# Scratch outputs and self-ordering of the per-edge select step in the gather phase of a two-layer gated GNN kernel

A Trainium2 kernel in raw Bass, reviewed for correctness before it was run.

## The reference

~~~python
import numpy as np
import jax
import jax.numpy as jnp
def _softmax(x, axis=-1):
    return jax.nn.softmax(x, axis=axis)
def _gelu(x):
    return jax.nn.gelu(x, approximate=True)
def _silu(x):
    return jax.nn.silu(x)
def _sigmoid(x):
    return jax.nn.sigmoid(x)
def _layernorm(x, axis=-1, eps=1e-05):
    m = jnp.mean(x, axis=axis, keepdims=True)
    v = jnp.var(x, axis=axis, keepdims=True)
    return (x - m) / jnp.sqrt(v + eps)
def _scatter_add(tgt, idx, src, axis=0):
    return tgt.at[idx].add(src)
def _segment_sum(src, seg, n):
    return jax.ops.segment_sum(src, seg, n)
kernel_name = 'mk_gnn_preln_d1_gnn_r8_a7d820'
def setup_inputs(seed: int=0):
    np.random.seed(seed)
    _w = jnp.asarray
    def _rec_inputs():
        import jax
        import jax.numpy as jnp
        _gk = jax.random.key(seed)
        x = 1.875e-06 + 0.1 * jax.random.normal(jax.random.fold_in(_gk, 1), (18750, 64), jnp.float32)
        _s = jax.random.randint(jax.random.fold_in(_gk, 2), (150000,), 0, 18750, jnp.int32)
        _d = jax.random.randint(jax.random.fold_in(_gk, 3), (150000,), 0, 18750, jnp.int32)
        _loop = jnp.arange(18750, dtype=jnp.int32)
        src = jnp.concatenate([_s, _d, _loop])
        dst = jnp.concatenate([_d, _s, _loop])
        _o = jnp.argsort(dst, stable=True)
        src = src[_o]
        dst = dst[_o]
        edge_weight1 = jax.random.uniform(jax.random.fold_in(_gk, 12), (318750, 1), jnp.float32, 0.0, 0.999998)
        return (x, src, dst, edge_weight1)
    x, src, dst, edge_weight1 = _rec_inputs()
    def _L0_gnn_setup():
        import jax, jax.numpy as jnp
        import numpy as np
        GAMMA = -0.45
        ZETA = 1.05
        EPS_NOISE = 1e-07
        EPS_DEG = 1e-06
        N_NODES = 18750
        N_EDGES = 125000
        DIM = 64
        def _denoise_gcn_layer(x, row, col, noise, nbW, nbb, selfW, selfb, attW, attb):
            f1 = x[row]
            f2 = x[col]
            h1 = jax.nn.relu(f1 @ nbW + nbb)
            h2 = jax.nn.relu(f2 @ selfW + selfb)
            log_alpha = jnp.concatenate([h1, h2], axis=1) @ attW + attb
            u = jnp.clip(noise, EPS_NOISE, 1.0 - EPS_NOISE)
            gate = jax.nn.sigmoid(jnp.log(u) - jnp.log1p(-u) + log_alpha)
            mask = jnp.clip(gate * (ZETA - GAMMA) + GAMMA, 0.0, 1.0)[:, 0]
            rowsum = jax.ops.segment_sum(mask, row, num_segments=N_NODES) + EPS_DEG
            d_inv_sqrt = jnp.clip(rowsum ** (-0.5), 0.0, 10.0)
            vals = mask * d_inv_sqrt[row] * d_inv_sqrt[col]
            msg = vals[:, None] * f2
            return jax.ops.segment_sum(msg, row, num_segments=N_NODES)
        key = jax.random.key(seed)
        ks = jax.random.split(key, 16)
        features = jax.random.normal(ks[0], (N_NODES, DIM), dtype=jnp.float32) * 0.1
        row = jax.random.randint(ks[1], (N_EDGES,), 0, N_NODES, dtype=jnp.int32)
        col = jax.random.randint(ks[2], (N_EDGES,), 0, N_NODES, dtype=jnp.int32)
        noise0 = jax.random.uniform(ks[3], (N_EDGES, 1), dtype=jnp.float32)
        noise1 = jax.random.uniform(ks[4], (N_EDGES, 1), dtype=jnp.float32)
        s = 1.0 / np.sqrt(DIM)
        def lin(k, fan_in, fan_out):
            return jax.random.uniform(k, (fan_in, fan_out), jnp.float32, -s, s)
        params = {'nbW0': lin(ks[5], DIM, DIM), 'nbb0': jnp.zeros((DIM,), jnp.float32), 'selfW0': lin(ks[6], DIM, DIM), 'selfb0': jnp.zeros((DIM,), jnp.float32), 'attW0': lin(ks[7], 2 * DIM, 1), 'attb0': jnp.zeros((1,), jnp.float32), 'nbW1': lin(ks[8], DIM, DIM), 'nbb1': jnp.zeros((DIM,), jnp.float32), 'selfW1': lin(ks[9], DIM, DIM), 'selfb1': jnp.zeros((DIM,), jnp.float32), 'attW1': lin(ks[10], 2 * DIM, 1), 'attb1': jnp.zeros((1,), jnp.float32)}
        return dict(features=features, row=row, col=col, noise0=noise0, noise1=noise1, **params)
    _L0_gnn_all = _L0_gnn_setup()
    _L0_gnn_in = {k: v for k, v in _L0_gnn_all.items() if k in ('nbW0', 'nbb0', 'selfW0', 'selfb0', 'attW0', 'attb0', 'nbW1', 'nbb1', 'selfW1', 'selfb1', 'attW1', 'attb1')}
    del _L0_gnn_all
    return {'x': x, 'src': src, 'dst': dst, 'edge_weight1': edge_weight1, 'L0_gnn_nbW0': _L0_gnn_in['nbW0'], 'L0_gnn_nbb0': _L0_gnn_in['nbb0'], 'L0_gnn_selfW0': _L0_gnn_in['selfW0'], 'L0_gnn_selfb0': _L0_gnn_in['selfb0'], 'L0_gnn_attW0': _L0_gnn_in['attW0'], 'L0_gnn_attb0': _L0_gnn_in['attb0'], 'L0_gnn_nbW1': _L0_gnn_in['nbW1'], 'L0_gnn_nbb1': _L0_gnn_in['nbb1'], 'L0_gnn_selfW1': _L0_gnn_in['selfW1'], 'L0_gnn_selfb1': _L0_gnn_in['selfb1'], 'L0_gnn_attW1': _L0_gnn_in['attW1'], 'L0_gnn_attb1': _L0_gnn_in['attb1']}
def reference(x, src, dst, edge_weight1, L0_gnn_nbW0, L0_gnn_nbb0, L0_gnn_selfW0, L0_gnn_selfb0, L0_gnn_attW0, L0_gnn_attb0, L0_gnn_nbW1, L0_gnn_nbb1, L0_gnn_selfW1, L0_gnn_selfb1, L0_gnn_attW1, L0_gnn_attb1):
    import jax
    import jax.numpy as jnp
    def _L0_gnn_ref(features, row, col, noise0, noise1, nbW0, nbb0, selfW0, selfb0, attW0, attb0, nbW1, nbb1, selfW1, selfb1, attW1, attb1):
        import jax, jax.numpy as jnp
        import numpy as np
        GAMMA = -0.45
        ZETA = 1.05
        EPS_NOISE = 1e-07
        EPS_DEG = 1e-06
        N_NODES = 18750
        N_EDGES = 125000
        DIM = 64
        def _denoise_gcn_layer(x, row, col, noise, nbW, nbb, selfW, selfb, attW, attb):
            f1 = x[row]
            f2 = x[col]
            h1 = jax.nn.relu(f1 @ nbW + nbb)
            h2 = jax.nn.relu(f2 @ selfW + selfb)
            log_alpha = jnp.concatenate([h1, h2], axis=1) @ attW + attb
            u = jnp.clip(noise, EPS_NOISE, 1.0 - EPS_NOISE)
            gate = jax.nn.sigmoid(jnp.log(u) - jnp.log1p(-u) + log_alpha)
            mask = jnp.clip(gate * (ZETA - GAMMA) + GAMMA, 0.0, 1.0)[:, 0]
            rowsum = jax.ops.segment_sum(mask, row, num_segments=N_NODES) + EPS_DEG
            d_inv_sqrt = jnp.clip(rowsum ** (-0.5), 0.0, 10.0)
            vals = mask * d_inv_sqrt[row] * d_inv_sqrt[col]
            msg = vals[:, None] * f2
            return jax.ops.segment_sum(msg, row, num_segments=N_NODES)
        x0 = features
        x1 = _denoise_gcn_layer(x0, row, col, noise0, nbW0, nbb0, selfW0, selfb0, attW0, attb0)
        x2 = _denoise_gcn_layer(x1, row, col, noise1, nbW1, nbb1, selfW1, selfb1, attW1, attb1)
        return x0 + x1 + x2
    h = jnp.maximum(_layernorm(x, axis=-1), 0.0)
    x = x + _L0_gnn_ref(h, src, dst, edge_weight1, edge_weight1, L0_gnn_nbW0, L0_gnn_nbb0, L0_gnn_selfW0, L0_gnn_selfb0, L0_gnn_attW0, L0_gnn_attb0, L0_gnn_nbW1, L0_gnn_nbb1, L0_gnn_selfW1, L0_gnn_selfb1, L0_gnn_attW1, L0_gnn_attb1)
    return x
_drawn_inputs = setup_inputs
def setup_inputs(seed=0):
    import zlib
    import numpy as np
    out = dict(_drawn_inputs(seed))
    spreads = {'L0_gnn_nbb0': (0.0, 0.8),
     'L0_gnn_selfb0': (0.0, 0.8),
     'L0_gnn_nbb1': (0.0, 0.8),
     'L0_gnn_selfb1': (0.0, 0.8)}
    factors = {'L0_gnn_nbW0': 3.231,
     'L0_gnn_selfW0': 2.739,
     'L0_gnn_nbW1': 8.0,
     'L0_gnn_selfW1': 8.0,
     'L0_gnn_attW1': 8.0}
    for name, (base, spread) in spreads.items():
        noise = np.random.default_rng([zlib.crc32(name.encode()), seed]).standard_normal(out[name].shape)
        drawn = base * np.exp(spread * noise) if base else spread * noise
        out[name] = jnp.asarray(drawn.astype(out[name].dtype))
    for name, factor in factors.items():
        out[name] = (out[name] * factor).astype(out[name].dtype)
    return out
~~~

## The kernel before

This version failed with a data race:

~~~text
RaceCondition: Single-core race (core 0)
WRITE(Sw) without proper synchronization with prior op WRITE(Sw) which is DVE instruction #227, but this WRITE is only synchronized with DVE instructions through #226.
Prior Instruction I-1997 : DVE TensorScalarPtr out=[dt.float32@Sw_set:[[2048, 128], [1, 147]], dt.float32@ga_set:R[DVE_tmp_1995][[2496, 128], [1, 1]]] in=[dt.float32@iota_set:[[147, 128], [1, 147]], dt.float32@hif_set:R[DVE_tmp_1998][[2496, 128], [1, 1]], dt.float32@psG_set:[[3072, 128], [1, 147]]] op0=AluOpType.is_equal reverse0=False op1=AluOpType.mult reverse1=False apply_transpose=False is_tensor_scalar_addr=False is_scalar_tensor_tensor=True is_tensor_tensor_scan=False negate_second_output=False 
Current Instruction I-2073 : DVE TensorScalarPtr out=[dt.float32@Sw_set:[[2048, 128], [1, 147]], dt.float32@gb_set:R[DVE_tmp_2071][[2496, 128], [1, 1]]] in=[dt.float32@iota_set:[[147, 128], [1, 147]], dt.float32@chif_set:R[DVE_tmp_2074][[2496, 128], [1, 1]], dt.float32@psG_set+1536:[[3072, 128], [1, 147]]] op0=AluOpType.is_equal reverse0=False op1=AluOpType.mult reverse1=False apply_transpose=False is_tensor_scalar_addr=False is_scalar_tensor_tensor=True is_tensor_tensor_scan=False negate_second_output=False 
~~~

~~~python
import concourse.bass as bass
from concourse import mybir
from contextlib import ExitStack
N, D, E = 18750, 64, 318750
P = 128
HI = -(-N // P)
NP = P * HI
CH = 8
SE = CH * P
RJ = 3
RP = -(-E // (SE * RJ))
NS = RP * RJ
NC = NS * CH
RW = RJ * SE
EP = NS * SE
PAD_ROW = NP
TABLE_ROWS = NP + P
GAMMA, ZETA = -0.45, 1.05
EPS_NOISE, EPS_DEG, EPS_LN = 1e-7, 1e-6, 1e-5
PIECES = 7
PH = HI // PIECES
PW = PH * D
ZW = TABLE_ROWS * D // P // 8
GH = 3
NG = HI // GH
assert HI % PIECES == 0 and HI % GH == 0 and NG % 2 == 1 and NS % 2 == 0
def build(nc, x, src, dst, noise, params, out):
    f32, bf16, i32, u16 = mybir.dt.float32, mybir.dt.bfloat16, mybir.dt.int32, mybir.dt.uint16
    ALU, ACT, AX = mybir.AluOpType, mybir.ActivationFunctionType, mybir.AxisListType
    row_d = nc.dram_tensor("row_d", (EP,), u16).ap()
    rlo_d = nc.dram_tensor("rlo_d", (EP,), u16).ap()
    clo_d = nc.dram_tensor("clo_d", (EP,), u16).ap()
    acc_d = nc.dram_tensor("acc_d", (P, HI * D), f32).ap()
    y_d = [nc.dram_tensor(f"y_d{L}", (NP, D), f32).ap() for L in range(2)]
    tab_d = [[nc.dram_tensor(f"tab_d{L}_{k}", (TABLE_ROWS, D), f32).ap() for k in range(CH)] for L in range(2)]
    ctx = ExitStack()
    with ctx:
        def sb(name, shape, dt):
            return ctx.enter_context(nc.sbuf_tensor(name, shape, dt))
        def sem(name):
            return ctx.enter_context(nc.semaphore(name))
        cur = sb("cur", [P, HI * D], f32)
        work = sb("work", [P, HI * D], f32)
        rowf = sb("rowf", [P, NC], f32)
        lof = sb("lof", [P, NC], f32)
        hif = sb("hif", [P, NC], f32)
        chif = sb("chif", [P, NC], f32)
        coli = sb("coli", [P, NC], i32)
        logit = sb("logit", [P, NC], f32)
        ga = sb("ga", [P, NC], f32)
        gb = sb("gb", [P, NC], f32)
        ones_lo = sb("ones_lo", [P, 2, SE], bf16)
        lo_bc = sb("lo_bc", [P, 2, SE], u16)
        row_bc = sb("row_bc", [P, 2, SE], u16)
        Z = sb("Z", [P, CH * (P + HI)], f32)
        G = sb("G", [P, 2, CH, D], f32)
        Sw = sb("Sw", [P, 2, CH, P], f32)
        Mo = sb("Mo", [P, 2, CH, D], f32)
        zero = sb("zero", [P, ZW], f32)
        iota = sb("iota", [P, HI], f32)
        pid = sb("pid", [P, 1], f32)
        trash = sb("trash", [P, 1], f32)
        ident = sb("ident", [P, P], f32)
        earlier = sb("earlier", [P, P], f32)
        W = [sb(f"W{L}", [D, 2 * D], f32) for L in range(2)]
        bias = [sb(f"bias{L}", [P, 1], f32) for L in range(2)]
        att = [sb(f"att{L}", [P, 2], f32) for L in range(2)]
        attb = [sb(f"attb{L}", [P, 1], f32) for L in range(2)]
        ab = sb("ab", [P, HI, 2], f32)
        abs3 = sb("abs3", [P, 3, 2, HI], bf16)
        abr = sb("abr", [P, 2, HI], f32)
        st = sb("st", [P, 2, PH], f32)
        eps = sb("eps", [P, 2], f32)
        dinv = sb("dinv", [P, HI], f32)
        ridx = sb("ridx", [P, 2, CH], i32)
        cidx = sb("cidx", [P, 2, CH], i32)
        cnt = sb("cnt", [P, CH], f32)
        dtmp = sb("dtmp", [P, CH], f32)
        psG = ctx.enter_context(nc.psum_tensor("psG", [P, 6, 512], f32))
        psR = ctx.enter_context(nc.psum_tensor("psR", [P, 512], f32))
        OA = Z[:, 0:CH * P].rearrange("p (k n) -> p k n", k=CH)
        OB = Z[:, CH * P:CH * (P + HI)].rearrange("p (k n) -> p k n", k=CH)
        junk = Sw[:, 0:2, :, :].rearrange("p a k n -> p (a k n)")[:, 0:CH * HI].rearrange("p (k n) -> p k n", k=CH)
        junk2 = zero
        junk2 = sb("junk2", [P, CH, P], f32)
        Xs = Z[:, 1536:1536 + 2 * GH * D].rearrange("p (s n) -> p s n", s=2)
        X = [work, cur]
        Y = [cur, work]
        A = [work[0:RP, i * RW:(i + 1) * RW] for i in range(3)]
        B = [cur[0:RP, i * RW:(i + 1) * RW] for i in range(3)]
        U = [t[0:RP, 0:RW // 2].bitcast(u16) for t in (logit, ga, gb)]
        s_pad, s_const, s_w, s_x = sem("s_pad"), sem("s_const"), sem("s_w"), sem("s_x")
        s_row, s_col, s_nz = sem("s_row"), sem("s_col"), sem("s_nz")
        s_u16, s_scr = sem("s_u16"), sem("s_scr")
        s_split, s_tp, s_tpe = sem("s_split"), sem("s_tp"), sem("s_tpe")
        s_dve, s_v2a, s_a2v = sem("s_dve"), sem("s_v2a"), sem("s_a2v")
        s_acc, s_accd = sem("s_acc"), sem("s_accd")
        s_stg = sem("s_stg")
        s_T, s_hT, s_mm, s_rT, s_sm, s_ab = (sem(n) for n in ("s_T", "s_hT", "s_mm", "s_rT", "s_sm", "s_ab"))
        s_abs = sem("s_abs")
        s_lo = [sem("s_lo_r"), sem("s_lo_c")]
        s_oh = [sem("s_oh_r"), sem("s_oh_c")]
        s_g = [sem("s_g_r"), sem("s_g_c")]
        s_sel = [sem("s_sel_r"), sem("s_sel_c")]
        s_oab, s_acm, s_R = sem("s_oab"), sem("s_acm"), sem("s_R")
        s_y, s_yd = sem("s_y"), sem("s_yd")
        s_zero = sem("s_zero")
        s_rb = [sem("s_rb0"), sem("s_rb1")]
        s_cnt, s_idx, s_sw, s_pm, s_mo = (sem(n) for n in ("s_cnt", "s_idx", "s_sw", "s_pm", "s_mo"))
        s_gat = [sem("s_gat0"), sem("s_gat1")]
        s_tab = [sem(f"s_tab{k}") for k in range(CH)]
        s_tl = [sem("s_tl0"), sem("s_tl1")]
        s_add, s_piece, s_outd = sem("s_add"), sem("s_piece"), sem("s_outd")
        def wait(eng, semaphore, value):
            if not isinstance(value, int) or value > 0:
                eng.wait_ge(semaphore, value)
        def steps(eng, n, body):
            body(0)
            with eng.Fori(1, n - 1) as i:
                body(i)
            body(n - 1)
        def rows_dma(eng, dram, tile, width, total, semaphore):
            full = total // width
            cut = full // 16 * 16
            for a, b in ((0, cut), (cut, full)):
                eng.dma_start(tile[a:b, 0:width], dram[a * width:b * width].rearrange("(p f) -> p f", f=width)).then_inc(semaphore, 16)
            rest = total - full * width
            eng.dma_start(tile[full:full + 1, 0:rest], dram[full * width:total].rearrange("(p f) -> p f", p=1)).then_inc(semaphore, 16)
        xv = x.rearrange("n d -> (n d)")
        block = ctx.enter_context(nc.Block())
        @block.sync
        def _(sp):
            sp.wait_ge(s_pad, 1)
            rows_dma(sp, src, A[0].bitcast(i32), RW, E, s_row)
            sp.wait_ge(s_pad, 2)
            rows_dma(sp, dst, A[1].bitcast(i32), RW, E, s_col)
            sp.wait_ge(s_pad, 3)
            rows_dma(sp, noise.rearrange("e o -> (e o)"), A[2], RW, E, s_nz)
            for L, (nbW, nbb, selfW, selfb, attW, attbias) in enumerate(params):
                sp.dma_start(W[L][:, 0:D], nbW).then_inc(s_w, 16)
                sp.dma_start(W[L][:, D:2 * D], selfW).then_inc(s_w, 16)
                sp.dma_start(bias[L][0:D, :], nbb.rearrange("(d o) -> d o", o=1)).then_inc(s_w, 16)
                sp.dma_start(bias[L][D:P, :], selfb.rearrange("(d o) -> d o", o=1)).then_inc(s_w, 16)
                sp.wait_ge(s_pad, 4)
                sp.dma_start(att[L][0:D, 0:1], attW[0:D, :]).then_inc(s_w, 16)
                sp.dma_start(att[L][D:P, 1:2], attW[D:2 * D, :]).then_inc(s_w, 16)
                sp.dma_start(attb[L][:, :], attbias.rearrange("(a o) -> a o", o=1).to_broadcast([P, 1])).then_inc(s_w, 16)
            for n, d in enumerate((row_d, rlo_d, clo_d)):
                sp.wait_ge(s_u16, n + 1)
                sp.dma_start(d.rearrange("(p f) -> p f", p=RP), U[n]).then_inc(s_scr, 16)
            sp.wait_ge(s_split, 4)
            rows_dma(sp, xv, cur, HI * D, N * D, s_x)
            sp.wait_ge(s_acc, 1)
            sp.dma_start(acc_d, cur[:, :]).then_inc(s_accd, 16)
            sp.wait_ge(s_scr, 48)
            for L in range(2):
                base = L * NS
                def load_lo(i):
                    for t, d in enumerate((rlo_d, clo_d)):
                        wait(sp, s_oh[t], base + i)
                        sp.dma_start(lo_bc[:, t, :], d[bass.ds(i * SE, SE)].rearrange("(o f) -> o f", o=1).to_broadcast([P, SE])).then_inc(s_lo[t], 16)
                steps(sp, NS, load_lo)
                sp.wait_ge(s_y, L + 1)
                sp.dma_start(y_d[L].rearrange("(p f) d -> p (f d)", p=P), Y[L][:, :]).then_inc(s_yd, 16)
                def load_row(i):
                    for h in range(2):
                        wait(sp, s_sw, base + i * 2 + h - 1)
                        sp.dma_start(row_bc[:, h, :], row_d[bass.ds((i * 2 + h) * SE, SE)].rearrange("(o f) -> o f", o=1).to_broadcast([P, SE])).then_inc(s_rb[h], 16)
                steps(sp, NS // 2, load_row)
                for k in range(CH):
                    sp.wait_ge(s_tab[k], 16 * NS * (L + 1))
                sp.wait_ge(s_yd, 16 * (L + 1))
                srcs = [tab_d[L][k][0:NP, :].rearrange("(p f) d -> p (f d)", p=P) for k in range(CH)] + [acc_d] * L
                before = 0 if L == 0 else PIECES * CH
                for i in range(PIECES):
                    for k, s_ in enumerate(srcs):
                        n = before + i * len(srcs) + k
                        if n >= before + 2:
                            sp.wait_ge(s_add, n - 1)
                        sp.dma_start(work[:, (n % 2) * PW:(n % 2 + 1) * PW], s_[:, i * PW:(i + 1) * PW]).then_inc(s_tl[n % 2], 16)
                    if L == 1:
                        sp.wait_ge(s_piece, i + 1)
                        o = work[:, (2 + i % 2) * PW:(3 + i % 2) * PW]
                        a, b = i * PW, (i + 1) * PW
                        full = N // HI
                        tail = (N - full * HI) * D
                        ov = out.rearrange("n d -> (n d)")
                        main = ov[0:full * HI * D].rearrange("(p f) -> p f", f=HI * D)
                        cut = full // 16 * 16
                        sp.dma_start(main[0:cut, a:b], o[0:cut, :]).then_inc(s_outd, 16)
                        sp.dma_start(main[cut:full, a:b], o[cut:full, :]).then_inc(s_outd, 16)
                        w = min(b, tail) - a
                        if w > 0:
                            sp.dma_start(ov[full * HI * D + a:full * HI * D + a + w].rearrange("(o f) -> o f", o=1), o[full:full + 1, 0:w]).then_inc(s_outd, 16)
            tail = (N - N // HI * HI) * D
            sp.wait_ge(s_outd, 16 * (2 * PIECES + -(-tail // PW)))
        @block.gpsimd
        def _(pool):
            pool.iota(iota[:, :], [[1, HI]], base=0, channel_multiplier=0, allow_small_or_imprecise_dtypes=True).then_inc(s_const, 1)
            pool.iota(pid[:, :], [[0, 1]], base=0, channel_multiplier=1, allow_small_or_imprecise_dtypes=True).then_inc(s_const, 1)
            pool.iota(trash[:, :], [[0, 1]], base=NP, channel_multiplier=1, allow_small_or_imprecise_dtypes=True).then_inc(s_const, 1)
            pool.memset(ident[:, :], 0.0).then_inc(s_const, 1)
            pool.memset(earlier[:, :], 1.0).then_inc(s_const, 1)
            pool.memset(zero[:, :], 0.0).then_inc(s_const, 1)
            pool.memset(eps[:, 0:1], EPS_LN).then_inc(s_const, 1)
            pool.memset(eps[:, 1:2], EPS_DEG).then_inc(s_const, 1)
            pool.wait_ge(s_const, 8)
            pool.affine_select(out=ident[:, :], in_=ident[:, :], compare_op=ALU.not_equal, fill=1.0, base=0,
                               pattern=[[-1, P]], channel_multiplier=1).then_inc(s_const, 1)
            pool.affine_select(out=earlier[:, :], in_=earlier[:, :], compare_op=ALU.is_gt, fill=0.0, base=0,
                               pattern=[[-1, P]], channel_multiplier=1).then_inc(s_const, 1)
            for L in range(2):
                base = L * NS
                pool.wait_ge(s_yd, 16 * (L + 1))
                pool.wait_ge(s_zero, 16 * CH * 8 * (L + 1))
                def body(i):
                    for h in range(2):
                        t = i * 2 + h
                        pool.wait_ge(s_idx, base + t + 1)
                        wait(pool, s_pm, base + t - 1)
                        for k in range(CH):
                            pool.indirect_dma_start(
                                out=G[:, h, k, :], out_offset=None, in_=y_d[L],
                                in_offset=bass.IndirectOffsetOnAxis(ap=cidx[:, h, k:k + 1], axis=0)).then_inc(s_gat[h], 16)
                        pool.wait_ge(s_mo, base + t + 1)
                        for k in range(CH):
                            wait(pool, s_tab[k], (base + t) * 16)
                            pool.indirect_dma_start(
                                out=tab_d[L][k], out_offset=bass.IndirectOffsetOnAxis(ap=ridx[:, h, k:k + 1], axis=0),
                                in_=Mo[:, h, k, :], in_offset=None, compute_op=ALU.add).then_inc(s_tab[k], 16)
                steps(pool, NS // 2, body)
            for k in range(CH):
                pool.wait_ge(s_tab[k], 16 * NS * 2)
        @block.scalar
        def _(act):
            def clear_tables(L):
                for k in range(CH):
                    t = tab_d[L][k].rearrange("(p r) d -> p (r d)", p=P)
                    for i in range(8):
                        act.dma_start(t[:, i * ZW:(i + 1) * ZW], zero[:, :]).then_inc(s_zero, 16)
            act.wait_ge(s_const, 8)
            clear_tables(0)
            act.wait_ge(s_v2a, 1)
            act.activation(logit[:, :], ga[:, :], ACT.Ln).then_inc(s_a2v, 1)
            act.activation(gb[:, :], ga[:, :], ACT.Ln, bias=1.0, scale=-1.0).then_inc(s_a2v, 1)
            for p_ in range(PIECES):
                act.wait_ge(s_v2a, 2 + p_)
                act.activation(st[:, 1, :], st[:, 0, :], ACT.Sqrt, bias=eps[:, 0:1], scale=1.0 / D).then_inc(s_a2v, 1)
            act.wait_ge(s_w, 16 * 14)
            for L in range(2):
                base = L * NS
                def node_group(g, slot):
                    n = L * NG + g
                    hT = Z[0:D, slot * 384:(slot + 1) * 384]
                    rT = Z[:, 768 + slot * 384:768 + (slot + 1) * 384]
                    act.wait_ge(s_T, n + 1)
                    act.activation(hT, psG[0:D, slot, 0:384], ACT.Copy).then_inc(s_hT, 1)
                    act.wait_ge(s_mm, n + 1)
                    wait(act, s_sm, n - 1)
                    act.activation(rT, psG[:, 2 + slot, 0:384], ACT.Relu, bias=bias[L][:, 0:1]).then_inc(s_rT, 1)
                def pair(i):
                    for s in range(2):
                        node_group(i * 2 + s, s)
                steps(act, NG // 2, pair)
                node_group(NG - 1, 0)
                act.wait_ge(s_v2a, 2 + PIECES + 2 * L)
                act.activation(gb[:, :], ga[:, :], ACT.Sigmoid).then_inc(s_a2v, 1)
                act.wait_ge(s_v2a, 3 + PIECES + 2 * L)
                act.activation(dinv[:, :], abr[:, 0, :], ACT.Sqrt).then_inc(s_a2v, 1)
                if L == 0:
                    clear_tables(1)
                def body(i):
                    for h in range(2):
                        t = i * 2 + h
                        act.wait_ge(s_pm, base + t + 1)
                        for k in range(CH):
                            wait(act, s_tab[k], (base + t - 1) * 16)
                        act.activation(Mo[:, h, :, :].rearrange("p k d -> p (k d)"), psG[:, h, :], ACT.Copy).then_inc(s_mo, 1)
                steps(act, NS // 2, body)
        @block.vector
        def _(dve):
            chained = [0]
            def link(ins):
                chained[0] += 1
                ins.then_inc(s_dve, 1)
                dve.wait_ge(s_dve, chained[0])
            dve.memset(A[0].bitcast(i32), PAD_ROW).then_inc(s_pad, 1)
            dve.memset(A[1].bitcast(i32), N - 1).then_inc(s_pad, 1)
            dve.memset(A[2], 0.5).then_inc(s_pad, 1)
            dve.memset(att[0][:, :], 0.0)
            dve.memset(att[1][:, :], 0.0).then_inc(s_pad, 1)
            def split(a, q, r):
                link(dve.tensor_scalar(q.bitcast(i32), a, 1.0 / HI, None, ALU.mult))
                link(dve.tensor_copy(q, q.bitcast(i32)))
                link(dve.scalar_tensor_tensor(r, q, -float(HI), a, ALU.mult, ALU.add))
                link(dve.scalar_tensor_tensor(q, r, 0.0, q, ALU.is_lt, ALU.subtract))
                link(dve.scalar_tensor_tensor(q, r, float(HI), q, ALU.is_ge, ALU.subtract))
                link(dve.scalar_tensor_tensor(a, q, -float(HI), a, ALU.mult, ALU.add))
            dve.wait_ge(s_row, 48)
            link(dve.tensor_copy(A[0], A[0].bitcast(i32)))
            dve.tensor_copy(U[0], A[0]).then_inc(s_u16, 1)
            split(A[0], B[0], B[2])
            dve.tensor_copy(U[1], B[0]).then_inc(s_u16, 1)
            dve.wait_ge(s_col, 48)
            link(dve.tensor_copy(A[1], A[1].bitcast(i32)))
            split(A[1], B[1], B[2])
            dve.tensor_copy(U[2], B[1]).then_inc(s_u16, 1)
            dve.wait_ge(s_nz, 48)
            dve.tensor_copy(B[2][:, 0:1], B[2][:, 0:1]).then_inc(s_split, 1)
            dest = [lof, hif, rowf, chif, gb]
            n = 0
            for a, d in enumerate(dest):
                dv = d[:, :].rearrange("q (p j k) -> q j k p", j=RJ, k=CH)
                for j in range(RJ):
                    for kk in range(2):
                        dve.wait_ge(s_tp, n + 1)
                        if a == 4 and j == 0 and kk == 0:
                            dve.wait_ge(s_scr, 48)
                        dve.tensor_copy(dv[:, j, 4 * kk:4 * kk + 4, :],
                                        psG[:, n % 6, 0:4 * RP].rearrange("q (k p) -> q k p", k=4)).then_inc(s_tpe, 1)
                        n += 1
            dve.wait_ge(s_tpe, n)
            link(dve.scalar_tensor_tensor(coli[:, :], rowf[:, :], float(HI), chif[:, :], ALU.mult, ALU.add))
            link(dve.scalar_tensor_tensor(rowf[:, :], lof[:, :], float(HI), hif[:, :], ALU.mult, ALU.add))
            dve.tensor_scalar(ga[:, :], gb[:, :], EPS_NOISE, 1.0 - EPS_NOISE, ALU.max, ALU.min).then_inc(s_v2a, 1)
            dve.wait_ge(s_a2v, 2)
            link(dve.tensor_tensor(logit[:, :], logit[:, :], gb[:, :], ALU.subtract))
            link(dve.memset(cur[96:P, :], 0.0))
            dve.sem_inc(s_split, 3)
            dve.wait_ge(s_x, 48)
            dve.wait_ge(s_const, 10)
            for p_ in range(PIECES):
                def piece(t):
                    return t[:, p_ * PW:(p_ + 1) * PW].rearrange("p (h d) -> p h d", d=D)
                sq = Z[:, 0:PW].rearrange("p (h d) -> p h d", d=D)
                s0, s1 = st[:, 0, :], st[:, 1, :]
                link(dve.tensor_reduce(s0, piece(cur), AX.X, ALU.add))
                link(dve.tensor_scalar(s1, s0, 1.0 / D, None, ALU.mult))
                link(dve.tensor_tensor(piece(work), piece(cur), s1.unsqueeze(2).to_broadcast([P, PH, D]), ALU.subtract))
                link(dve.tensor_tensor(sq, piece(work), piece(work), ALU.mult))
                dve.tensor_reduce(s0, sq, AX.X, ALU.add).then_inc(s_v2a, 1)
                dve.wait_ge(s_a2v, 3 + p_)
                link(dve.reciprocal(s0, s1))
                link(dve.tensor_tensor(piece(work), piece(work), s0.unsqueeze(2).to_broadcast([P, PH, D]), ALU.mult))
                link(dve.tensor_scalar(piece(work), piece(work), 0.0, None, ALU.max))
                link(dve.tensor_tensor(piece(cur), piece(cur), piece(work), ALU.add))
            dve.sem_inc(s_acc, 1)
            for L in range(2):
                base = L * NS
                def stage(g, slot):
                    wait(dve, s_T, L * NG + g - 1)
                    dve.tensor_copy(Xs[:, slot, :], X[L][:, bass.ds(g * (GH * D), GH * D)]).then_inc(s_stg, 1)
                def node_group(g, slot):
                    n = L * NG + g
                    dve.wait_ge(s_sm, n + 1)
                    dve.tensor_copy(ab[:, bass.ds(g * GH, GH), :], psG[:, 4 + slot, 0:2 * GH].rearrange("p (h t) -> p h t", t=2)).then_inc(s_ab, 1)
                def pair(i):
                    for s in range(2):
                        stage(i * 2 + s, s)
                    for s in range(2):
                        node_group(i * 2 + s, s)
                steps(dve, NG // 2, pair)
                stage(NG - 1, 0)
                node_group(NG - 1, 0)
                dve.wait_ge(s_ab, NG * (L + 1))
                abv = ab[:, :, :].rearrange("p h t -> p t h")
                link(dve.tensor_copy(abs3[:, 0, :, :], abv))
                link(dve.tensor_tensor(abr[:, :, :], abv, abs3[:, 0, :, :], ALU.subtract))
                link(dve.tensor_copy(abs3[:, 1, :, :], abr[:, :, :]))
                link(dve.tensor_tensor(abr[:, :, :], abr[:, :, :], abs3[:, 1, :, :], ALU.subtract))
                dve.tensor_copy(abs3[:, 2, :, :], abr[:, :, :]).then_inc(s_abs, 1)
                def one_hot(t, i):
                    dve.wait_ge(s_lo[t], (base + i + 1) * 16)
                    wait(dve, s_g[t], base + i)
                    dve.tensor_scalar(ones_lo[:, t, :], lo_bc[:, t, :], pid[:, 0:1], None, ALU.is_equal).then_inc(s_oh[t], 1)
                def select(t, i):
                    dve.wait_ge(s_g[t], base + i + 1)
                    for k in range(CH):
                        c = i * CH + k
                        ins = dve.scalar_tensor_tensor(
                            junk[:, k, :], iota[:, :], (hif, chif)[t][:, bass.ds(c, 1)],
                            psG[:, 3 * t + k // 3, (k % 3) * HI:(k % 3 + 1) * HI], ALU.is_equal, ALU.mult,
                            accum_out=(ga, gb)[t][:, bass.ds(c, 1)])
                    ins.then_inc(s_sel[t], 1)
                def gather(i, last=False):
                    one_hot(1, i)
                    select(0, i)
                    if not last:
                        one_hot(0, i + 1)
                    select(1, i)
                one_hot(0, 0)
                with dve.Fori(0, NS - 1) as i:
                    gather(i)
                gather(NS - 1, True)
                dve.wait_ge(s_sel[1], base + NS)
                link(dve.scalar_tensor_tensor(ga[:, :], ga[:, :], attb[L][:, 0:1], gb[:, :], ALU.add, ALU.add))
                dve.tensor_tensor(ga[:, :], ga[:, :], logit[:, :], ALU.add).then_inc(s_v2a, 1)
                dve.wait_ge(s_a2v, 3 + PIECES + 2 * L)
                link(dve.tensor_scalar(ga[:, :], gb[:, :], ZETA - GAMMA, GAMMA, ALU.mult, ALU.add))
                link(dve.tensor_scalar(ga[:, :], ga[:, :], 0.0, 1.0, ALU.max, ALU.min))
                def scatter(i):
                    for k in range(CH):
                        n = (base + i) * CH + k
                        c = i * CH + k
                        wait(dve, s_acm, n - CH + 1)
                        dve.tensor_scalar(OA[:, k, :], iota[:, 0:P], lof[:, bass.ds(c, 1)], ga[:, bass.ds(c, 1)], ALU.is_equal, ALU.mult)
                        dve.tensor_scalar(OB[:, k, :], iota[:, :], hif[:, bass.ds(c, 1)], None, ALU.is_equal).then_inc(s_oab, 1)
                steps(dve, NS, scatter)
                dve.wait_ge(s_R, L + 1)
                dve.tensor_scalar(abr[:, 0, :], psR[:, 0:HI], EPS_DEG, None, ALU.add).then_inc(s_v2a, 1)
                dve.wait_ge(s_a2v, 4 + PIECES + 2 * L)
                link(dve.reciprocal(abr[:, 1, :], dinv[:, :]))
                link(dve.tensor_scalar(dinv[:, :], abr[:, 1, :], 0.0, 10.0, ALU.max, ALU.min))
                if L == 0:
                    dve.wait_ge(s_accd, 16)
                dve.tensor_tensor(Y[L][:, :].rearrange("p (h d) -> p h d", d=D), X[L][:, :].rearrange("p (h d) -> p h d", d=D),
                                  dinv[:, :].unsqueeze(2).to_broadcast([P, HI, D]), ALU.mult).then_inc(s_y, 1)
                def body(i):
                    for h in range(2):
                        t = i * 2 + h
                        c = t * CH
                        dve.wait_ge(s_rb[h], ((base // 2) + i + 1) * 16)
                        for k in range(CH):
                            dve.scalar_tensor_tensor(junk2[:, k, :], row_bc[:, h, k * P:(k + 1) * P], rowf[:, bass.ds(c + k, 1)],
                                                     earlier[:, :], ALU.is_equal, ALU.mult, accum_out=cnt[:, k:k + 1])
                        for k in range(CH):
                            wait(dve, s_tab[k], (base + t - 1) * 16)
                        dve.tensor_copy(cidx[:, h, :], coli[:, bass.ds(c, CH)])
                        dve.tensor_scalar(dtmp[:, :], rowf[:, bass.ds(c, CH)], -1.0, trash[:, 0:1], ALU.mult, ALU.add).then_inc(s_cnt, 1)
                        dve.wait_ge(s_cnt, (base + t) * 2 + 1)
                        dve.scalar_tensor_tensor(dtmp[:, :], cnt[:, :], 1.0, dtmp[:, :], ALU.min, ALU.mult).then_inc(s_cnt, 1)
                        dve.wait_ge(s_cnt, (base + t) * 2 + 2)
                        dve.tensor_tensor(ridx[:, h, :], dtmp[:, :], rowf[:, bass.ds(c, CH)], ALU.add).then_inc(s_idx, 1)
                        wait(dve, s_pm, base + t - 1)
                        for k in range(CH):
                            ins = dve.tensor_scalar(Sw[:, h, k, :], row_bc[:, h, k * P:(k + 1) * P], rowf[:, bass.ds(c + k, 1)],
                                                    ga[:, bass.ds(c + k, 1)], ALU.is_equal, ALU.mult)
                        ins.then_inc(s_sw, 1)
                steps(dve, NS // 2, body)
                parts = CH + L
                before = 0 if L == 0 else PIECES * CH
                for p_ in range(PIECES):
                    S = work[:, (2 + p_ % 2) * PW:(3 + p_ % 2) * PW]
                    if L == 1 and p_ >= 2:
                        tail = (N - N // HI * HI) * D
                        dve.wait_ge(s_outd, 16 * sum(2 + (j * PW < tail) for j in range(p_ - 1)))
                    for k in range(parts):
                        n = before + p_ * parts + k
                        dve.wait_ge(s_tl[n % 2], 16 * (n // 2 + 1))
                        T = work[:, (n % 2) * PW:(n % 2 + 1) * PW]
                        if k == 0:
                            ins = dve.tensor_copy(S, T)
                        else:
                            ins = dve.tensor_tensor(S, S, T, ALU.add)
                        ins.then_inc(s_add, 1)
                        dve.wait_ge(s_add, n + 1)
                        if k == CH - 1:
                            Sv = S.rearrange("p (h d) -> p h d", d=D)
                            dv = dinv[:, p_ * PH:(p_ + 1) * PH].unsqueeze(2).to_broadcast([P, PH, D])
                            C = cur[:, p_ * PW:(p_ + 1) * PW]
                            if L == 0:
                                link(dve.tensor_tensor(C.rearrange("p (h d) -> p h d", d=D), Sv, dv, ALU.mult))
                            else:
                                link(dve.tensor_tensor(Sv, Sv, dv, ALU.mult))
                                link(dve.tensor_tensor(S, S, C, ALU.add))
                    if L == 1:
                        dve.sem_inc(s_piece, 1)
        @block.tensor
        def _(pe):
            pe.wait_ge(s_const, 10)
            n = 0
            pe.wait_ge(s_split, 1)
            for a in (B[0], A[0], B[1], A[1], A[2]):
                for j in range(RJ):
                    for kk in range(2):
                        if n >= 6:
                            pe.wait_ge(s_tpe, n - 5)
                        for k in range(4):
                            f = (j * CH + kk * 4 + k) * P
                            ins = pe.transpose(psG[:, n % 6, k * RP:(k + 1) * RP], a[:, f:f + P], ident[0:RP, 0:RP])
                        ins.then_inc(s_tp, 1)
                        n += 1
            pe.wait_ge(s_w, 16 * 14)
            for L in range(2):
                base = L * NS
                def pair(i, slots=2):
                    for s in range(slots):
                        g = i * 2 + s
                        pe.wait_ge(s_stg, L * NG + g + 1)
                        for b in range(GH):
                            ins = pe.transpose(psG[0:D, s, b * P:(b + 1) * P], Xs[:, s, b * D:(b + 1) * D], ident[:, :])
                        ins.then_inc(s_T, 1)
                    for s in range(slots):
                        n = L * NG + i * 2 + s
                        pe.wait_ge(s_hT, n + 1)
                        wait(pe, s_rT, n - 1)
                        pe.matmul(psG[:, 2 + s, 0:384], W[L][:, :], Z[0:D, s * 384:(s + 1) * 384], start=True, stop=True).then_inc(s_mm, 1)
                    for s in range(slots):
                        n = L * NG + i * 2 + s
                        pe.wait_ge(s_rT, n + 1)
                        wait(pe, s_ab, n - 1)
                        rT = Z[:, 768 + s * 384:768 + (s + 1) * 384]
                        for b in range(GH):
                            ins = pe.matmul(psG[:, 4 + s, 2 * b:2 * b + 2], rT[:, b * P:(b + 1) * P], att[L][:, :], start=True, stop=True)
                        ins.then_inc(s_sm, 1)
                steps(pe, NG // 2, pair)
                pair(NG // 2, 1)
                pe.wait_ge(s_abs, L + 1)
                def gather(i):
                    for t in range(2):
                        pe.wait_ge(s_oh[t], base + i + 1)
                        wait(pe, s_sel[t], base + i)
                        for k in range(CH):
                            for m in range(3):
                                ins = pe.matmul(psG[:, 3 * t + k // 3, (k % 3) * HI:(k % 3 + 1) * HI],
                                                ones_lo[:, t, k * P:(k + 1) * P], abs3[:, m, t, :], start=m == 0, stop=m == 2)
                        ins.then_inc(s_g[t], 1)
                steps(pe, NS, gather)
                pe.matmul(psR[:, 0:HI], zero[:, 0:P], zero[:, 0:HI], start=True, stop=False)
                def scatter(i):
                    for k in range(CH):
                        pe.wait_ge(s_oab, (base + i) * CH + k + 1)
                        pe.matmul(psR[:, 0:HI], OA[:, k, :], OB[:, k, :], start=False, stop=False).then_inc(s_acm, 1)
                steps(pe, NS, scatter)
                pe.matmul(psR[:, 0:HI], zero[:, 0:P], zero[:, 0:HI], start=False, stop=True).then_inc(s_R, 1)
                def body(i):
                    for h in range(2):
                        t = i * 2 + h
                        pe.wait_ge(s_sw, base + t + 1)
                        pe.wait_ge(s_gat[h], (base // 2 + i + 1) * 16 * CH)
                        wait(pe, s_mo, base + t - 1)
                        for k in range(CH):
                            ins = pe.matmul(psG[:, h, k * D:(k + 1) * D], Sw[:, h, k, :], G[:, h, k, :], start=True, stop=True)
                        ins.then_inc(s_pm, 1)
                steps(pe, NS // 2, body)
_PARAMS = ['nbW', 'nbb', 'selfW', 'selfb', 'attW', 'attb']
_INS = ['x', 'src', 'dst', 'edge_weight1'] + [f'L0_gnn_{p}{L}' for L in range(2) for p in _PARAMS]
def kernel(**inputs):
    import numpy as _np
    import concourse.bacc as _bacc
    from concourse import mybir as _mybir
    from concourse.bass_utils import run_bass_kernel_spmd as _run
    nc = _bacc.Bacc("TRN2", target_bir_lowering=False, num_devices=1)
    arrays, args = {}, []
    for name in _INS:
        a = _np.ascontiguousarray(inputs[name])
        arrays[f"in_{name}_dram"] = a
        args.append(nc.dram_tensor(f"in_{name}_dram", a.shape, _mybir.dt.from_np(a.dtype), kind="ExternalInput").ap())
    out = nc.dram_tensor("out_0_dram", (N, D), _mybir.dt.float32, kind="ExternalOutput").ap()
    build(nc, *args[:4], [args[4:10], args[10:16]], out)
    r = _run(nc, [arrays], core_ids=[0])
    return r.results[0]["out_0_dram"]
~~~

## The change

The select step uses a masked multiply with `accum_out` to pick one value per edge; its full-width elementwise result is thrown away. The change gives the row side and the column side separate scratch areas: the row side keeps the front of `Sw`, and the column side takes the front of `Z`, which is idle between the node phase and the degree scatter. A wait on `s_sel[t]` orders each trip's scratch writes after the previous trip's writes on the same side. The overlap of one side's select with the other side's matmuls is kept.

~~~diff
--- before.py
+++ after.py
@@ -79,10 +79,10 @@
         psG = ctx.enter_context(nc.psum_tensor("psG", [P, 6, 512], f32))
         psR = ctx.enter_context(nc.psum_tensor("psR", [P, 512], f32))
         OA = Z[:, 0:CH * P].rearrange("p (k n) -> p k n", k=CH)
         OB = Z[:, CH * P:CH * (P + HI)].rearrange("p (k n) -> p k n", k=CH)
-        junk = Sw[:, 0:2, :, :].rearrange("p a k n -> p (a k n)")[:, 0:CH * HI].rearrange("p (k n) -> p k n", k=CH)
-        junk2 = zero
+        junk = [t.rearrange("p (k n) -> p k n", k=CH) for t in
+                (Sw[:, :, :, :].rearrange("p a k n -> p (a k n)")[:, 0:CH * HI], Z[:, 0:CH * HI])]
         junk2 = sb("junk2", [P, CH, P], f32)
         Xs = Z[:, 1536:1536 + 2 * GH * D].rearrange("p (s n) -> p s n", s=2)
         X = [work, cur]
         Y = [cur, work]
@@ -374,12 +374,13 @@
                     wait(dve, s_g[t], base + i)
                     dve.tensor_scalar(ones_lo[:, t, :], lo_bc[:, t, :], pid[:, 0:1], None, ALU.is_equal).then_inc(s_oh[t], 1)
                 def select(t, i):
                     dve.wait_ge(s_g[t], base + i + 1)
+                    wait(dve, s_sel[t], base + i)
                     for k in range(CH):
                         c = i * CH + k
                         ins = dve.scalar_tensor_tensor(
-                            junk[:, k, :], iota[:, :], (hif, chif)[t][:, bass.ds(c, 1)],
+                            junk[t][:, k, :], iota[:, :], (hif, chif)[t][:, bass.ds(c, 1)],
                             psG[:, 3 * t + k // 3, (k % 3) * HI:(k % 3 + 1) * HI], ALU.is_equal, ALU.mult,
                             accum_out=(ga, gb)[t][:, bass.ds(c, 1)])
                     ins.then_inc(s_sel[t], 1)
                 def gather(i, last=False):
~~~

## The check

The check is the build for the chip, then a run in the instruction-level simulator with its race detector on. The run must end, and the outputs must be finite and agree with the reference within bounds. The ways it can end:

A. it passes
B. a data race: two accesses to the same memory (SBUF, PSUM or DRAM) that nothing orders, a PSUM bank conflict among them
C. a semaphore race: a wait that different increments can meet, or an increment or clear that is not ordered with a wait and can change what the wait sees
D. deadlock or hang: instructions wait on each other for ever, whether the build finds the cycle, the simulator stops, or the run times out
E. NaN or inf turns up in an output or on the way
F. wrong values: finite, but they differ from the reference by more than the check allows
G. a read of memory that was never written or still holds another tile's data, or an access out of bounds
H. the build refuses the kernel: no space, an operand or instruction that the hardware rules do not allow, or a check of the builder such as low-precision accumulation
I. the chip stops the program with an error

## The review, before the run

**The reported race.** `select(0,0)` and `select(1,0)` wrote the same `Sw` bytes. They now write `Sw` flat 0:1176 and `Z[:, 0:1176]`. Across trips, `wait(dve, s_sel[t], base + i)` needs `base+i` increments, and the last of eight instructions in trip i-1 supplies exactly that. The eight `k` slices of 147 columns are disjoint, and so are the `ga`/`gb` columns. This race is closed.

**New use of `Z`.**
- Earlier users are `sq`, `hT` and `rT`. The `sq` writes are linked. PE's reads and ACT's writes precede `s_sm`, which DVE awaits, and `s_g[1]` comes later still.
- `Xs` starts at 1536, outside the scratch.
- `OA`/`OB` overwrite the scratch only after `dve.wait_ge(s_sel[1], base + NS)`.
- In layer 1, PE's layer-0 reads of `Sw` and `Z` are ordered through `s_mo`, `s_tab`, `s_tl` and `s_g`.

**Gather counts.** NS=312. `s_oh[0]` gets 1+311 increments and `s_oh[1]` gets 312, matching PE's and SP's trips. PE writes banks 0–2 and 3–5 alternately, guarded by `s_sel[t]`. No cycle of waits found.

**Degree scatter.** `s_acm >= n-7` frees slot k. `s_oab` orders `OA`/`OB` before the matmul. `psR` is closed by `s_R`. The `s_v2a`/`s_a2v` counts (9, 10, 11, 12 against 10, 11, 12, 13) match.

**Message body, never reached before.** `G`, `Mo`, `Sw`, `cidx`, `ridx` and `row_bc` are reused two trips later, behind `s_pm`, `s_tab`, `s_mo` and `s_sw`. `junk2` and `cnt` are covered by the two `s_cnt` waits.

`dtmp` is not covered. Trip t ends its use with `dve.tensor_tensor(ridx[:, h, :], dtmp[:, :], ...)`, which increments `s_idx`; DVE never waits on `s_idx`. Trip t+1 then overwrites `dtmp` with `dve.tensor_scalar(dtmp[:, :], ...)`.

For t=0 to t=1 in layer 0:
- The last DVE self-wait is `s_cnt >= 2`, which covers the instruction just before the `ridx` add.
- `s_pm` and `s_tab` waits are skipped because their values are not positive.
- `s_rb[1]` comes from a load whose `s_sw` wait is also skipped (value 0).

On later trips `s_tab` and `s_rb` carry order only through trip t-1. So a DVE read of `dtmp` and the next DVE write are one instruction outside the known order. The earlier report shows that the detector does not accept DVE program order for write after write. If it treats write after read alike, it stops here. This place deserves the least trust.

**DMA semaphores.** Most have one generation in flight: `s_tl`, `s_rb`, `s_gat` by slot, `s_tab` by chunk. Two do not.
- `s_zero`: Pool waits for 1024 in layer 0, while ACT may already have issued `clear_tables(1)` on it without awaiting the first 64 DMAs.
- `s_outd`: at `p_ = 2` DVE waits for 48, while piece 1's three stores can be in flight beside piece 0's three.

The Trainium skill's "DMA: Bandwidth & Descriptors" says two in-flight DMAs sharing a semaphore can meet an intermediate count before the first has landed. Both are semaphore-race candidates, likely later than the first `dtmp` overwrite: DVE can reach trip 1 while the `y_d` store still runs.

**Values.**
- Duplicate rows in a chunk go to distinct trash rows NP+p, so scatter indices are unique.
- The first pad edge keeps row NP, and partition 0 is never redirected, so there is no clash.
- Pad lo=128 matches no partition.
- Splitting `ab` into three bf16 parts keeps about fp32 accuracy.
- The layer-1 sum adds `cur` and `acc_d`, as the reference does.
- Tables are cleared in 8×1184 columns = 148×64, complete.

**Build.** The new views fit: 1176 ≤ 2048 and 1176 ≤ 2200. No new allocation is made.

Chances: A 0.22, B 0.50, C 0.18, D 0.03, E 0.01, F 0.03, G 0.01, H 0.01, I 0.01.

Forecast: B.

## The result

The version failed with a semaphore race.

~~~text
SemaphoreRace: Pool (I-504) waits for semaphore $138 s_zero >= 1024, which can be met by Activation (I-1255) (incremented it to 16), Activation (I-1256) (incremented it to 32), Activation (I-1257) (incremented it to 48), Activation (I-1258) (incremented it to 64), Activation (I-1259) (incremented it to 80), Activation (I-1260) (incremented it to 96), Activation (I-1261) (incremented it to 112), Activation (I-1262) (incremented it to 128), Activation (I-1263) (incremented it to 144), Activation (I-1264) (incremented it to 160), Activation (I-1265) (incremented it to 176), Activation (I-1266) (incremented it to 192), Activation (I-1267) (incremented it to 208), Activation (I-1268) (incremented it to 224), Activation (I-1269) (incremented it to 240), Activation (I-1270) (incremented it to 256), Activation (I-1271) (incremented it to 272), Activation (I-1272) (incremented it to 288), Activation (I-1273) (incremented it to 304), Activation (I-1274) (incremented it to 320), Activation (I-1275) (incremented it to 336), Activation (I-1276) (incremented it to 352), Activation (I-1277) (incremented it to 368), Activation (I-1278) (incremented it to 384), Activation (I-1279) (incremented it to 400), Activation (I-1280) (incremented it to 416), Activation (I-1281) (incremented it to 432), Ac [cut]
~~~

## The repair

A later version passed the same check. Against the failing version:

~~~diff
--- before.py
+++ after.py
@@ -104,13 +104,13 @@
         s_sel = [sem("s_sel_r"), sem("s_sel_c")]
         s_oab, s_acm, s_R = sem("s_oab"), sem("s_acm"), sem("s_R")
         s_y, s_yd = sem("s_y"), sem("s_yd")
-        s_zero = sem("s_zero")
+        s_zero = [sem("s_zero0"), sem("s_zero1")]
         s_rb = [sem("s_rb0"), sem("s_rb1")]
         s_cnt, s_idx, s_sw, s_pm, s_mo = (sem(n) for n in ("s_cnt", "s_idx", "s_sw", "s_pm", "s_mo"))
         s_gat = [sem("s_gat0"), sem("s_gat1")]
         s_tab = [sem(f"s_tab{k}") for k in range(CH)]
         s_tl = [sem("s_tl0"), sem("s_tl1")]
-        s_add, s_piece, s_outd = sem("s_add"), sem("s_piece"), sem("s_outd")
+        s_add, s_piece, s_outd = sem("s_add"), sem("s_piece"), [sem("s_outd0"), sem("s_outd1")]
         def wait(eng, semaphore, value):
             if not isinstance(value, int) or value > 0:
                 eng.wait_ge(semaphore, value)
@@ -126,6 +126,9 @@
                 eng.dma_start(tile[a:b, 0:width], dram[a * width:b * width].rearrange("(p f) -> p f", f=width)).then_inc(semaphore, 16)
             rest = total - full * width
             eng.dma_start(tile[full:full + 1, 0:rest], dram[full * width:total].rearrange("(p f) -> p f", p=1)).then_inc(semaphore, 16)
+        def stored(i):
+            tail = (N - N // HI * HI) * D
+            return 16 * sum(2 + (j * PW < tail) for j in range(i % 2, i + 1, 2))
         xv = x.rearrange("n d -> (n d)")
         block = ctx.enter_context(nc.Block())
         @block.sync
@@ -187,13 +190,13 @@
                         ov = out.rearrange("n d -> (n d)")
                         main = ov[0:full * HI * D].rearrange("(p f) -> p f", f=HI * D)
                         cut = full // 16 * 16
-                        sp.dma_start(main[0:cut, a:b], o[0:cut, :]).then_inc(s_outd, 16)
-                        sp.dma_start(main[cut:full, a:b], o[cut:full, :]).then_inc(s_outd, 16)
+                        sp.dma_start(main[0:cut, a:b], o[0:cut, :]).then_inc(s_outd[i % 2], 16)
+                        sp.dma_start(main[cut:full, a:b], o[cut:full, :]).then_inc(s_outd[i % 2], 16)
                         w = min(b, tail) - a
                         if w > 0:
-                            sp.dma_start(ov[full * HI * D + a:full * HI * D + a + w].rearrange("(o f) -> o f", o=1), o[full:full + 1, 0:w]).then_inc(s_outd, 16)
-            tail = (N - N // HI * HI) * D
-            sp.wait_ge(s_outd, 16 * (2 * PIECES + -(-tail // PW)))
+                            sp.dma_start(ov[full * HI * D + a:full * HI * D + a + w].rearrange("(o f) -> o f", o=1), o[full:full + 1, 0:w]).then_inc(s_outd[i % 2], 16)
+            for i in (PIECES - 2, PIECES - 1):
+                sp.wait_ge(s_outd[i % 2], stored(i))
         @block.gpsimd
         def _(pool):
             pool.iota(iota[:, :], [[1, HI]], base=0, channel_multiplier=0, allow_small_or_imprecise_dtypes=True).then_inc(s_const, 1)
@@ -212,7 +215,7 @@
             for L in range(2):
                 base = L * NS
                 pool.wait_ge(s_yd, 16 * (L + 1))
-                pool.wait_ge(s_zero, 16 * CH * 8 * (L + 1))
+                pool.wait_ge(s_zero[L], 16 * CH * 8)
                 def body(i):
                     for h in range(2):
                         t = i * 2 + h
@@ -237,7 +240,7 @@
                 for k in range(CH):
                     t = tab_d[L][k].rearrange("(p r) d -> p (r d)", p=P)
                     for i in range(8):
-                        act.dma_start(t[:, i * ZW:(i + 1) * ZW], zero[:, :]).then_inc(s_zero, 16)
+                        act.dma_start(t[:, i * ZW:(i + 1) * ZW], zero[:, :]).then_inc(s_zero[L], 16)
             act.wait_ge(s_const, 8)
             clear_tables(0)
             act.wait_ge(s_v2a, 1)
@@ -420,6 +423,7 @@
                     for h in range(2):
                         t = i * 2 + h
                         c = t * CH
+                        wait(dve, s_idx, base + t)
                         dve.wait_ge(s_rb[h], ((base // 2) + i + 1) * 16)
                         for k in range(CH):
                             dve.scalar_tensor_tensor(junk2[:, k, :], row_bc[:, h, k * P:(k + 1) * P], rowf[:, bass.ds(c + k, 1)],
@@ -443,8 +447,7 @@
                 for p_ in range(PIECES):
                     S = work[:, (2 + p_ % 2) * PW:(3 + p_ % 2) * PW]
                     if L == 1 and p_ >= 2:
-                        tail = (N - N // HI * HI) * D
-                        dve.wait_ge(s_outd, 16 * sum(2 + (j * PW < tail) for j in range(p_ - 1)))
+                        dve.wait_ge(s_outd[p_ % 2], stored(p_ - 2))
                     for k in range(parts):
                         n = before + p_ * parts + k
                         dve.wait_ge(s_tl[n % 2], 16 * (n // 2 + 1))
~~~

## Why

**The fault.** `s_zero` is one semaphore for two generations of table clears. `clear_tables` issues `CH` × 8 = 64 DMAs, each ending in `.then_inc(s_zero, 16)`, so one call adds 1024. ACT calls `clear_tables(0)` near its start. It calls `clear_tables(1)` inside the layer-0 trip, under `if L == 0:`, directly after the `dinv` square root. Nothing on ACT waits for the first 64 DMAs before the second 64 are issued.

Pool's layer-0 wait is `pool.wait_ge(s_zero, 16 * CH * 8 * (L + 1))`, which is 1024. It is meant to say that all 64 layer-0 clears have landed. A count of 1024 says that only if no other increment can be included. Here 128 DMAs can contribute 2048, and any 64 of them reach 1024.

**The order of events.** Pool first passes `pool.wait_ge(s_yd, 16 * (L + 1))`. That needs the `y_d` store, which needs `s_y`. DVE raises `s_y` only after `dve.wait_ge(s_a2v, 4 + PIECES + 2 * L)`, the increment of ACT's `dinv` square root. ACT's next code is `clear_tables(1)`. So Pool is held until after the point where ACT is free to issue the second batch, and nothing orders that batch after Pool's wait. The tool names this wait: "Pool (I-504) waits for semaphore $138 s_zero >= 1024". The list of Activation increments starts at 16 and is cut, so its end is not shown.

The layer-1 wait is for 2048, the sum of every increment there is, so it is not ambiguous.

The change under review does not touch `s_zero`; the fault was already in the version before. The `Sw` race named earlier is not the one reported now.

**The repair.** Three lines remove the reported fault:
- the declaration `s_zero = [sem("s_zero0"), sem("s_zero1")]`;
- `.then_inc(s_zero[L], 16)` in `clear_tables`;
- `pool.wait_ge(s_zero[L], 16 * CH * 8)` on Pool.

Each semaphore now receives exactly 1024, and its wait needs all of it. This is a cure: the count can be reached only by the DMAs the wait is about. The passing version still has 64 DMAs on one semaphore for one wait, so several DMAs on one semaphore were not the objection. The mixed generations were.

**The other lines.**
- Splitting `s_outd` by `i % 2`, with `stored(i)`, removes the same shape of fault elsewhere. At `p_ = 2` DVE waited for 48, piece 0's three stores, while piece 1's three could be in flight on the same semaphore. With the split, `stored(0)` is 48 and `stored(2)` is 96. The final waits, `stored(5)` = 128 and `stored(6)` = 160, add up to the former 288.
- `wait(dve, s_idx, base + t)` orders the previous trip's read of `dtmp` by the `ridx` add before the next write of `dtmp`.

Neither touches `s_zero`.

**Not settled.** All three edits were run together. Whether the tool would have reported `s_outd` or `dtmp` with only `s_zero` repaired was not run. Nor is it shown whether DVE had reached message trip 1 when the run stopped.

## On a chip

It could do harm: the Trainium skill's "DMA: Bandwidth & Descriptors" says a wait can pass early when a second DMA in flight fills the count on a shared semaphore, and a late zero write could then wipe accumulated messages. By the code, the layer-0 clears are issued before the node, gather and degree phases, so they have probably landed by then. No chip run is shown.

## The review in hindsight

The review named the cause and chose another letter. It wrote of `s_zero` that "ACT may already have issued `clear_tables(1)` on it without awaiting the first 64 DMAs", and gave C 0.18 against 0.50 for B.

The step that went wrong was ranking `dtmp` first. It rested on a condition left open, "If it treats write after read alike, it stops here", and on the order claim "later than the first `dtmp` overwrite: DVE can reach trip 1 while the `y_d` store still runs".

The `s_zero` finding needed no such condition. Following Pool's wait back through `s_yd`, `s_y` and `s_a2v` leads to the ACT instruction directly before `clear_tables(1)`, so the second batch is free to be issued before Pool can pass the wait. Writing out 64 × 16 = 1024 needed against 2048 available would have given C a case that did not rest on that open condition.

Its account of `s_outd` and of the missing `s_idx` wait matches what the repair changed, and the `Sw` race it called closed was not the one reported.

## What to carry to other kernels

For each DMA semaphore, add up every increment that may be issued before a wait is passed. If the total exceeds the waited value, the wait does not tell which transfers have landed, unless the surplus transfers are issued only after the earlier ones are known to have landed, as Pool's own wait does for `s_tab[k]`. Look especially where one helper is called a second time, early, for the next layer or buffer, and give each generation in flight its own semaphore. Many DMAs on one semaphore were accepted by the check where the wait needs all of them, as the passing version shows. After one race is repaired, check the whole later program, since the run may not have reached it before.
